# A change to a kernel

A Trainium2 kernel in raw Bass. Each change is traced through the code before it is run; then its result is given, and at the end why.

## The inputs

The reference program's inputs, by name, type and shape:

~~~text
x: float32 [128, 64, 128]
ctx_1024: float32 [128, 64, 128]
L0_xattn_sa_wq: float32 [128, 128]
L0_xattn_sa_bq: float32 [128]
L0_xattn_sa_wk: float32 [128, 128]
L0_xattn_sa_bk: float32 [128]
L0_xattn_sa_wv: float32 [128, 128]
L0_xattn_sa_bv: float32 [128]
L0_xattn_sa_wo: float32 [128, 128]
L0_xattn_sa_bo: float32 [128]
L0_xattn_ca_wq: float32 [128, 128]
L0_xattn_ca_bq: float32 [128]
L0_xattn_ca_wk: float32 [128, 128]
L0_xattn_ca_bk: float32 [128]
L0_xattn_ca_wv: float32 [128, 128]
L0_xattn_ca_bv: float32 [128]
L0_xattn_ca_wo: float32 [128, 128]
L0_xattn_ca_bo: float32 [128]
L0_xattn_ln1_g: float32 [128]
L0_xattn_ln1_b: float32 [128]
L0_xattn_ln2_g: float32 [128]
L0_xattn_ln2_b: float32 [128]
L0_xattn_ln3_g: float32 [128]
L0_xattn_ln3_b: float32 [128]
L0_xattn_router_w: float32 [128, 8]
L0_xattn_router_b: float32 [8]
L0_xattn_e_w1: float32 [8, 128, 512]
L0_xattn_e_b1: float32 [8, 512]
L0_xattn_e_w2: float32 [8, 512, 128]
L0_xattn_e_b2: float32 [8, 128]
L1_xattn_wq: float32 [128, 128]
L1_xattn_bq: float32 [128]
L1_xattn_wk: float32 [128, 128]
L1_xattn_bk: float32 [128]
L1_xattn_wv: float32 [128, 128]
L1_xattn_bv: float32 [128]
L1_xattn_wo: float32 [128, 128]
L1_xattn_bo: float32 [128]
L1_xattn_ln1_g: float32 [128]
L1_xattn_ln1_b: float32 [128]
L1_xattn_ln2_g: float32 [128]
L1_xattn_ln2_b: float32 [128]
L1_xattn_w1: float32 [128, 512]
L1_xattn_b1: float32 [512]
L1_xattn_w2: float32 [512, 128]
L1_xattn_b2: float32 [128]
~~~

## The kernel

This version passes the check below. Parts that the changes do not touch are left out, as marked.

~~~python
from contextlib import ExitStack
import concourse.bass as bass
from concourse import mybir
F32 = mybir.dt.float32
BF16 = mybir.dt.bfloat16
ALU = mybir.AluOpType
ACT = mybir.ActivationFunctionType
AX = mybir.AxisListType
P = 128
D = 128
NBATCH, SEQ = 128, 64
T = NBATCH * SEQ
# ... lines 13 to 16 left out
GP = GT // P
NG = T // GT
# ... lines 19 to 21 left out
SCALE = float(HD) ** -0.5
EPS = 1e-5
I32, U32 = mybir.dt.int32, mybir.dt.uint32
TT = T // P
TU = 8
# ... lines 27 to 32 stand in the diff
RT = 1024
RB = 4
MASKED = -1.0e30
def beyond(count, least):
    return not isinstance(count, int) or count > least
def before(count, end):
    return not isinstance(count, int) or count < end
# ... lines 40 to 43 left out
    def sb(self, name, shape, dt=F32):
        return self.ctx.enter_context(self.nc.sbuf_tensor(self.prefix + name, shape, dt))
    def ps(self, name, shape, dt=F32):
        return self.ctx.enter_context(self.nc.psum_tensor(self.prefix + name, shape, dt))
    def sem(self, name):
        self.sems.append(self.ctx.enter_context(self.nc.semaphore(self.prefix + name)))
        return self.sems[-1]
# ... lines 51 to 61 left out
def over_groups(eng, step, peeled=1, tail=1):
# ... lines 63 to 69 left out
class LayerNorm:
    def __init__(self, n, name, y, gain, shift, consts):
        self.y, self.gain, self.shift, self.consts = y, gain, shift, consts
        self.tick = n.sb(name + "_tick", [1, 1])
# ... lines 74 to 84 left out
        self.rstd_ready = n.sem(name + "_rstd_ready")
        self.nb_ready = n.sem(name + "_nb_ready")
# ... lines 87 to 89 left out
    def dve_statistics(self, dve, g, u, k, y_ready, count):
        dve.wait_ge(y_ready, count)
# ... lines 92 to 94 left out
    def dve_moments(self, dve, g, u, k):
        dve.wait_ge(self.stats_ready, g + 1)
        if beyond(k, 0):
            dve.wait_ge(self.nb_ready, g - 1)
# ... lines 99 to 102 left out
    def pool_rstd(self, pool, g, u, k):
# ... lines 104 to 107 left out
        pool.tensor_tensor(self.rstd[:, u, :], self.mv[:, u, :, 1], self.consts.eps[:, 0:GP],
                           ALU.add).then_inc(self.var_ready, 1)
        pool.wait_ge(self.var_ready, g + 1)
        pool.tensor_tensor(self.rstd[:, u, :], self.rstd[:, u, :], self.consts.minus_half[:, 0:GP],
                           ALU.pow).then_inc(self.rstd_ready, 1)
        pool.wait_ge(self.rstd_ready, g + 1)
        pool.tensor_tensor(self.nb[:, u, :], self.neg[:, u, :], self.rstd[:, u, :], ALU.mult).then_inc(
            self.nb_ready, 1)
    def act_scale(self, act, g, u, k):
        act.wait_ge(self.nb_ready, g + 1)
# ... lines 118 to 123 left out
    def pool_gain(self, pool, g, u, k, free):
# ... lines 125 to 127 left out
        pool.tensor_tensor(self.zg[:, u], self.z[:, u], gain, ALU.mult).then_inc(self.zg_ready, 1)
        pool.wait_ge(self.zg_ready, g + 1)
        free(g, u, k)
        pool.tensor_tensor(self.out[:, :, :], self.zg[:, u], shift, ALU.add).then_inc(self.out_ready, 1)
def load_constants(nc, n, c, w):
# ... lines 133 to 139 left out
    c.eps = n.sb("eps", [P, 3 * GP])
# ... lines 141 to 169 left out
    with nc.psum_tensor("bias_gain", [P, 3], F32) as bg, nc.Block() as block:
        @block.sync
        def _(sp):
            for name, t in c.mat.items():
                sp.dma_start(t[:, :], dram[name]).then_inc(ld, 16)
            for name, t in c.col.items():
                sp.dma_start(t[:, :], dram[name].rearrange("(p o) -> p o", o=1)).then_inc(ld, 16)
            for name, t in c.row.items():
                sp.dma_start(t[:, :], dram[name].rearrange("(o d) -> o d", o=1).broadcast_to([P, D])).then_inc(ld, 16)
            sp.dma_start(c.rw[:, :], dram["rw"]).then_inc(ld, 16)
            sp.dma_start(c.rb[:, :], dram["rb"].rearrange("(o d) -> o d", o=1).broadcast_to([P, E])).then_inc(ld, 16)
            sp.wait_ge(ld, 16 * nloads)
        @block.tensor
        def _(pe):
            pe.wait_ge(ld, 16 * nloads)
            for i, name in enumerate(("q", "k", "v")):
                mm = pe.matmul(bg[:, i:i + 1], c.mat["l1_w" + name][:, :], c.col["l1_ln1_b"][:, 0:1],
                               start=True, stop=True)
            mm.then_inc(shifted, 1)
        @block.gpsimd
        def _(pool):
            pool.memset(c.minus_half[:, :], -0.5)
            pool.memset(c.minus_one[:, :], -1.0)
            pool.memset(c.eps[:, :], EPS)
            pool.iota(c.rowi[:, :], [[0, 1]], base=0, channel_multiplier=1).then_inc(made, 1)
            pool.iota(c.coli[:, :], [[1, SEQ]], base=0, channel_multiplier=0).then_inc(made, 1)
            pool.iota(c.headi[:, :, :], [[1, H], [0, HD]], base=0, channel_multiplier=0).then_inc(made, 1)
            pool.memset(c.ident[:, :], 0.0).then_inc(made, 1)
            pool.wait_ge(made, 4)
            pool.affine_select(out=c.ident[:, :], in_=c.ident[:, :], compare_op=ALU.not_equal, fill=1.0, base=0,
                               pattern=[[-1, P]], channel_multiplier=1).then_inc(made, 1)
        @block.vector
        def _(dve):
# ... lines 203 to 237 left out
            for i, name in enumerate(("q", "k", "v")):
                bias = c.col["l1_b" + name]
                dve.tensor_tensor(bias[:, :], bias[:, :], bg[:, i:i + 1], ALU.add).then_inc(shifted, 1)
# ... lines 241 to 243 left out
def attention_phase(nc, c, tag, layer, q_src, kv_src, x_src, out_tok, out_tr, causal, gain, shift, store_y):
# ... lines 245 to 247 left out
    with ExitStack() as ctx:
# ... lines 249 to 287 left out
        xb_ready, y_ready = n.sem("xb_ready"), n.sem("y_ready")
# ... lines 289 to 292 left out
        with nc.Block() as block:
            @block.sync
            def _(sp):
                def load_q(g):
                    if beyond(g, 0):
                        sp.wait_ge(q_ready, g)
                    sp.dma_start(qx[:, :], q_src[:, bass.ts(g, GT)]).then_inc(in_q, 16)
                def load_k(g):
                    if beyond(g, 0):
                        sp.wait_ge(k_ready, g)
                    sp.dma_start(kx[:, :], kv_src[:, bass.ts(g, GT)]).then_inc(in_k, 16)
                def load_v(g):
                    if beyond(g, 0):
                        sp.wait_ge(v_ready, g)
                    sp.dma_start(vin[:, :], kv_src[:, bass.ts(g, GT)]).then_inc(in_v, 16)
                def load_x(g, u, k):
                    if beyond(k, 0):
                        sp.wait_ge(xb_ready, g - 1)
                    sp.dma_start(xr[:, u], x_v[bass.ds(g, 1)].rearrange("o p t d -> p (o t) d")).then_inc(in_x[u], 16)
                def store(g, u):
                    if store_y:
                        sp.wait_ge(y_ready, g + 1)
# ... lines 315 to 318 left out
                    sp.dma_start(tok_v[bass.ds(g, 1)].rearrange("o p t d -> p (o t) d"), src).then_inc(
                        tok_out[u], 16)
                    sp.wait_ge(xt_ready, g + 1)
                    sp.dma_start(out_tr[:, bass.ts(g, GT)], xt[:, u, :]).then_inc(tr_out[u], 16)
# ... lines 323 to 330 left out
                def step(g, u, k, first, last):
                    if before(g, NG - 2):
                        load_q(g + 2)
                        if before(g, NG - 3):
                            load_k(g + 3)
                    if not last:
                        load_v(g + 1)
                    if before(g, NG - 2):
                        load_x(g + 2, u, k + 1)
                    if beyond(k, 0):
                        store(g - 2, u)
# ... lines 342 to 348 left out
            def _(pe):
                def scores(g, h):
# ... lines 351 to 355 left out
                    for b in range(QB):
                        t = SEQ * (QB * h + b)
                        for r in range(4):
                            rows = slice(32 * r, 32 * r + 32)
# ... lines 360 to 362 left out
                    if causal:
                        for f in range(2):
                            for r in range(4):
                                rows = slice(32 * r, 32 * r + 32)
# ... lines 367 to 440 left out
                def step(g, last):
# ... lines 442 to 444 left out
                    if not last:
                        if beyond(g, 1):
                            pe.wait_ge(y_ready, g - 1)
# ... lines 448 to 465 left out
                    else:
                        pe.wait_ge(y_ready, g - 1)
# ... lines 468 to 488 left out
                pe.wait_ge(y_ready, NG - 1)
# ... lines 490 to 493 left out
                pe.wait_ge(y_ready, NG)
                turn_x(NG - 1)
            @block.scalar
            def _(act):
# ... lines 498 to 507 left out
                def copy_v(g):
# ... lines 509 to 511 left out
                    for j in range(2):
                        half = slice(64 * j, 64 * j + 64)
# ... lines 514 to 579 left out
            def _(dve):
# ... lines 581 to 596 left out
                def normalise(g, h, u, k):
# ... lines 598 to 602 left out
                    dve.tensor_tensor(ot[:, GT // 2 * h:GT // 2 * h + GT // 2], ps_o[:, GT // 2:GT], ov[:, h, :],
                                      ALU.mult).then_inc(ot_ready, 1)
                def residual(g, u, k):
# ... lines 606 to 609 left out
                    dve.tensor_tensor(y[:, u], ps_g[:, :].rearrange("p (t d) -> p t d", t=GP), xb[:, u],
                                      ALU.add).then_inc(y_ready, 1)
# ... lines 612 to 618 left out
                dve.tensor_tensor(bob[:, :], ps_g[:, 0:D], bo[:, :], ALU.add).then_inc(bob_ready, 1)
# ... lines 620 to 658 left out
            def _(pool):
                def mask_k(g, h, u):
# ... lines 661 to 665 left out
                    for j in range(2):
                        ins = pool.tensor_tensor(kb[:, j, cols], kt[:, u, cols],
                                                 c.side[:, 2 + j:3 + j].broadcast_to([P, GT // 2]), ALU.mult)
                    ins.then_inc(kb_ready, 1)
                def mask_q(g, h, u):
# ... lines 671 to 675 left out
                    for a in range(2):
                        ins = pool.tensor_tensor(qb[:, QB * h:QB * h + QB, a, :],
# ... lines 678 to 680 left out
                def spread(quad, h):
# ... lines 682 to 684 left out
                    pool.tensor_tensor(rcx[:, h], rc[:, h, None, :].broadcast_to([P, QB, SEQ]),
                                       c.own[:, :, None].broadcast_to([P, QB, SEQ]), ALU.mult).then_inc(rcx_ready, 1)
                def add_bias(g, u, k):
                    pool.wait_ge(in_x[u], 16 * (k + 1))
                    if beyond(k, 0):
                        pool.wait_ge(y_ready, g - 1)
                    pool.tensor_tensor(xb[:, u], xr[:, u], bob[:, None, :].broadcast_to([P, GP, D]),
                                       ALU.add).then_inc(xb_ready, 1)
# ... lines 693 to 701 left out
                def step(g, u, k, first, last):
                    if not first:
                        spread(g * 2 - 2, 0)
                    if beyond(k, 0):
                        ln.pool_rstd(pool, g - 2, u, k - 1)
                    if not last:
                        mask_q(g + 1, 0, 1 - u)
                        mask_q(g + 1, 1, 1 - u)
                        mask_k(g + 1, 1, 1 - u)
                    if beyond(k, 0):
                        ln.pool_gain(pool, g - 2, u, k - 1, out_free)
                    if not first:
                        spread(g * 2 - 1, 1)
                    add_bias(g, u, k)
                    if before(g, NG - 2):
                        mask_k(g + 2, 0, u)
# ... lines 718 to 725 left out
def route_phase(nc, c, r, tag, xt_src, experts):
    with ExitStack() as ctx:
        n = Names(nc, ctx, tag)
        rx = n.sb("rx", [P, RB, RT])
        ps_l = n.ps("ps_l", [P, TT, E])
        ps_rank = n.ps("ps_rank", [P, TT, E])
        ps_tot = n.ps("ps_tot", [P, TT, E])
        ps_tok = n.ps("ps_tok", [P, NT])
        w = {m: n.sb("w_" + m, [P, TT, E]) for m in ("lg", "sh", "ex", "p", "eq", "key", "m1", "rest", "m2", "both",
                                                     "slot")}
        v = {m: n.sb("v_" + m, [P, TT]) for m in ("mx", "sum", "inv", "p1", "k1", "p2", "k2", "dp", "ed", "den")}
        order = n.sb("order", [P, TT, E])
        tot = n.sb("tot", [P, E, TT])
        keep = n.sb("keep", [P, E, TT])
        above = n.sb("above", [P, E, TT])
        start = n.sb("start", [P, E, TT])
        ce = {m: n.sb("ce_" + m, [P, E]) for m in ("rows", "tiles", "end", "base", "one")}
        cei = n.sb("cei", [P, E], I32)
        sloti = n.sb("sloti", [P, 2, TT], I32)
        rowi = n.sb("rowi", [P, 2, 2, TT], I32)
        rowf = n.sb("rowf", [P, 2, 2, TT])
        slotf = n.sb("slotf", [P, 2, TT])
        tri = n.sb("tri", [P, P])
        ones = n.sb("ones", [P, P])
        numi = n.sb("numi", [P, NT], I32)
# ... lines 751 to 756 stand in the diff
        row_hot = n.sb("row_hot", [P, HOT, P])
        tile_hot = n.sb("tile_hot", [P, HOT, NT])
        in_r = [n.sem(f"in_r{i}") for i in range(RB)]
        lg_ready, made, chain, work_ready = n.sem("lg_ready"), n.sem("made"), n.sem("chain"), n.sem("work_ready")
        exp_done, both_ready, rank_ready = n.sem("exp_done"), n.sem("both_ready"), n.sem("rank_ready")
        hot_ready, hot_used = n.sem("hot_ready"), n.sem("hot_used")
        with nc.Block() as block:
            @block.sync
            def _(sp):
                def load(g, u):
                    if beyond(g, RB - 1):
                        sp.wait_ge(lg_ready, g - RB + 1)
                    sp.dma_start(rx[:, u, :], xt_src[:, bass.ts(g, RT)]).then_inc(in_r[u], 16)
                for u in range(RB):
                    load(u, u)
                with sp.Fori(1, T // RT // RB) as k:
                    for u in range(RB):
                        load(k * RB + u, u)
                sp.dma_start(r.experts[:, :, W1:W1 + FF], experts[0].rearrange("e p f -> p e f")).then_inc(
                    r.loaded, 16)
                sp.dma_start(r.experts[:, :, B1:B1 + FC], experts[1].rearrange("p (e c) -> p e c", e=E)).then_inc(
                    r.loaded, 16)
                for e in range(E):
                    sp.dma_start(r.experts[:, e, W2:W2 + FF].rearrange("p (c d) -> p c d", c=FC),
                                 experts[2][e].rearrange("(c p) d -> p c d", p=P)).then_inc(r.loaded, 16)
                sp.dma_start(r.experts[:, :, B2:B2 + D], experts[3].rearrange("(o e) d -> o e d", o=1).broadcast_to(
                    [P, E, D])).then_inc(r.loaded, 16)
            @block.tensor
            def _(pe):
# ... lines 786 to 799 left out
                def hot(m, s, first, last):
                    pe.wait_ge(hot_ready, m + 1)
                    pe.matmul(ps_tok[:, :], row_hot[:, s, :], tile_hot[:, s, :], start=first,
                              stop=last).then_inc(hot_used, 1)
# ... lines 804 to 811 left out
            def _(act):
                act.wait_ge(work_ready, 1)
                act.activation(w["ex"][:, :, :], w["sh"][:, :, :], ACT.Exp).then_inc(exp_done, 1)
                act.wait_ge(work_ready, 2)
                act.activation(v["ed"][:, :], v["dp"][:, :], ACT.Exp).then_inc(exp_done, 1)
            @block.vector
            def _(dve):
                steps = [0]
                def linked(ins):
                    steps[0] += 1
                    ins.then_inc(chain, 1)
                    dve.wait_ge(chain, steps[0])
# ... lines 824 to 830 left out
                dve.wait_ge(lg_ready, T // RT)
# ... lines 832 to 851 left out
                dve.tensor_tensor(w["both"][:, :, :], w["m1"][:, :, :], w["m2"][:, :, :], ALU.add).then_inc(
# ... lines 853 to 855 left out
                linked(dve.tensor_scalar(v["den"][:, :], v["ed"][:, :], 1.0, None, ALU.add))
                linked(dve.reciprocal(r.weight[:, 0, :], v["den"][:, :]))
                dve.tensor_tensor(r.weight[:, 1, :], v["ed"][:, :], r.weight[:, 0, :], ALU.mult)
                dve.wait_ge(rank_ready, 1)
                linked(dve.tensor_copy(tot[:, :, :], ps_tot[:, :, :].rearrange("p t e -> p e t")))
                linked(dve.tensor_tensor_scan(above[:, :, :].rearrange("p e t -> p (e t)"),
                                              keep[:, :, :].rearrange("p e t -> p (e t)"),
                                              tot[:, :, :].rearrange("p e t -> p (e t)"), 0.0, ALU.mult, ALU.add))
                linked(dve.tensor_scalar(ce["rows"][:, :], above[:, :, TT - 1], float(P - 1), None, ALU.add))
                linked(dve.tensor_copy(cei[:, :], ce["rows"][:, :]))
                linked(dve.tensor_scalar(cei[:, :], cei[:, :], 7, None, ALU.logical_shift_right))
                linked(dve.tensor_copy(ce["tiles"][:, :], cei[:, :]))
                linked(dve.tensor_tensor_scan(ce["end"][:, :], ce["one"][:, :], ce["tiles"][:, :], 0.0, ALU.mult,
                                              ALU.add))
                linked(dve.tensor_tensor(ce["base"][:, :], ce["end"][:, :], ce["tiles"][:, :], ALU.subtract))
                linked(dve.tensor_scalar(ce["base"][:, :], ce["base"][:, :], float(P), None, ALU.mult))
                linked(dve.tensor_tensor(start[:, :, :], above[:, :, :], tot[:, :, :], ALU.subtract))
                linked(dve.tensor_tensor(start[:, :, :], start[:, :, :],
                                         ce["base"][:, :, None].broadcast_to([P, E, TT]), ALU.add))
                linked(dve.tensor_tensor(w["slot"][:, :, :], ps_rank[:, :, :],
                                         start[:, :, :].rearrange("p e t -> p t e"), ALU.add))
                for choice, m_n in enumerate(("m1", "m2")):
# ... lines 878 to 884 stand in the diff
                tile_of = rowf[:, 0].rearrange("p c t -> p (c t)")
                row_of = rowf[:, 1].rearrange("p c t -> p (c t)")
                linked(dve.tensor_tensor(after[:, :, :], num[0:1, :, None].broadcast_to([1, NT, E]),
                                         ce["end"][0:1, None, :].broadcast_to([1, NT, E]), ALU.is_ge))
                linked(dve.tensor_reduce(expf[:, :], after[:, :, :], AX.X, ALU.add))
                linked(dve.tensor_scalar(expf[:, :], expf[:, :], float(E - 1), None, ALU.min))
                dve.tensor_copy(r.expert[:, :], expf[:, :])
                def hot(m, s, early):
                    if not early:
                        dve.wait_ge(hot_used, m - HOT + 1)
# ... lines 895 to 909 stand in the diff
                pool.wait_ge(made, 1)
                pool.iota(toki[:, :], [[P, TT]], base=0, channel_multiplier=1).then_inc(made, 1)
                pool.memset(ones[:, :], 1.0)
                pool.memset(ce["one"][:, :], 1.0)
                pool.memset(tri[:, :], 1.0)
                pool.memset(keep[:, :, :], 1.0).then_inc(made, 1)
                pool.wait_ge(made, 3)
                pool.memset(keep[:, :, 0:1], 0.0).then_inc(made, 1)
                pool.wait_ge(made, 4)
                pool.affine_select(out=tri[:, :], in_=tri[:, :], compare_op=ALU.is_gt, fill=0.0, base=0,
                                   pattern=[[1, P]], channel_multiplier=-1).then_inc(made, 1)
        n.clear()
def mlp_phase(nc, c, tag, xt_src, x_src, w1_dram, b1_dram, w2_dram, b2, out_tok):
    with ExitStack() as ctx:
# ... lines 924 to 937 left out
        y_out = [n.sem(f"y_out{i}") for i in range(2)]
        h_ready, hid_ready, o_ready = n.sem("h_ready"), n.sem("hid_ready"), n.sem("o_ready")
        used, xb_ready, y_ready = n.sem("hid_used"), n.sem("xb_ready"), n.sem("y_ready")
        x_v = x_src.rearrange("(g t p) d -> g p t d", t=GP, p=P)
        out_v = out_tok.rearrange("(g t p) d -> g p t d", t=GP, p=P)
        with nc.Block() as block:
            @block.sync
            def _(sp):
# ... lines 946 to 948 left out
                def load(g, u, k):
# ... lines 950 to 952 left out
                    sp.dma_start(xt[:, u, :], xt_src[:, bass.ts(g, GT)]).then_inc(in_t[u], 16)
                    sp.dma_start(xr[:, u], x_v[bass.ds(g, 1)].rearrange("o p t d -> p (o t) d")).then_inc(in_x[u], 16)
                def step(g, u, k, first, last):
                    if not first and not last:
                        load(g + 1, 1 - u, k if u == 0 else k + 1)
                    sp.wait_ge(y_ready, g + 1)
                    sp.dma_start(out_v[bass.ds(g, 1)].rearrange("o p t d -> p (o t) d"), y[:, u]).then_inc(
                        y_out[u], 16)
# ... lines 961 to 963 left out
                for u in range(2):
                    sp.wait_ge(y_out[u], 16 * (NG // 2))
            @block.tensor
            def _(pe):
# ... lines 968 to 976 left out
                def down(g, u, k, f):
                    m = g * FC + f
                    pe.wait_ge(hid_ready, m + 1)
                    if f == 0 and beyond(k, 0):
                        pe.wait_ge(y_ready, g - 1)
# ... lines 982 to 985 left out
                def step(g, u, k, first, last):
                    for f in range(FC):
                        if f < FC - 1:
                            up(g, u, k, f + 1)
                        elif not last:
                            up(g + 1, 1 - u, k if u == 0 else k + 1, 0)
                        down(g, u, k, f)
# ... lines 993 to 995 left out
            def _(act):
                act.wait_ge(ld, 48)
                def step(g, u, k, first, last):
                    for f in range(FC):
                        m = g * FC + f
                        act.wait_ge(h_ready, m + 1)
                        if beyond(m, 1):
                            act.wait_ge(used, m - 1)
                        act.activation(hid[:, f % 2, :], ps_h[f % 2][:, :], ACT.Gelu,
                                       bias=b1[:, f:f + 1]).then_inc(hid_ready, 1)
                over_groups(act, step)
            @block.vector
            def _(dve):
                def step(g, u, k, first, last):
                    dve.wait_ge(used, FC * (g + 1))
                    dve.wait_ge(xb_ready, g + 1)
                    if beyond(k, 0):
                        dve.wait_ge(y_out[u], 16 * k)
                    dve.tensor_tensor(y[:, u], ps_y[u][:, :, :], xb[:, u], ALU.add).then_inc(y_ready, 1)
                over_groups(dve, step)
            @block.gpsimd
            def _(pool):
                def step(g, u, k, first, last):
                    pool.wait_ge(in_x[u], 16 * (k + 1))
                    if beyond(k, 0):
                        pool.wait_ge(y_ready, g - 1)
                    pool.tensor_tensor(xb[:, u], xr[:, u], b2[:, None, :].broadcast_to([P, GP, D]),
                                       ALU.add).then_inc(xb_ready, 1)
                over_groups(pool, step)
        n.clear()
def over_tiles(eng, step):
    for s in range(TU):
        step(s, s, 0, True, False)
    with eng.Fori(1, NT // TU - 1) as q:
        for s in range(TU):
            step(q * TU + s, s, q, False, False)
    for s in range(TU):
        step(NT - TU + s, s, NT // TU - 1, False, True)
# ... lines 1034 to 1041 stand in the diff
        hb = n.sb("hb", [P, 2, FC, P])
        hg = n.sb("hg", [P, 2, FC, P])
        y = n.sb("y", [P, TU, D])
        ps_x = [n.ps(f"ps_x{i}", [P, P]) for i in range(2)]
        ps_h = [n.ps(f"ps_h{i}", [P, FC, P]) for i in range(HB)]
        ps_y = [n.ps(f"ps_y{i}", [P, D]) for i in range(2)]
        xg_in = [n.sem(f"xg_in{i}") for i in range(TU)]
        y_out = [n.sem(f"y_out{i}") for i in range(TU)]
        copied, turned, xt_ready, wt_ready = n.sem("copied"), n.sem("turned"), n.sem("xt_ready"), n.sem("wt_ready")
        h_ready, hb_ready, hg_ready = n.sem("h_ready"), n.sem("hb_ready"), n.sem("hg_ready")
        down_ready, y_ready = n.sem("down_ready"), n.sem("y_ready")
# ... lines 1053 to 1082 stand in the diff
                    pe.wait_ge(xg_in[s], 16 * (q + 1))
                    if beyond(i, 1):
                        pe.wait_ge(xt_ready, i - 1)
                    pe.transpose(ps_x[s % 2][:, :], xg[:, s, :], c.ident[:, :]).then_inc(turned, 1)
# ... lines 1087 to 1095 left out
                def down(i, s):
                    pe.wait_ge(hg_ready, i + 1)
                    if beyond(i, 1):
                        pe.wait_ge(y_ready, i - 1)
# ... lines 1100 to 1103 left out
                def step(i, s, q, first, last):
                    if inside(s, last, 3):
                        turn(i + 3, (s + 3) % TU, q + (s + 3) // TU)
                    if inside(s, last, 2):
                        up(i + 2, (s + 2) % TU)
                    down(i, s)
# ... lines 1110 to 1116 left out
            def _(act):
                def copy_x(i, s):
                    act.wait_ge(turned, i + 1)
                    if beyond(i, HB - 1):
                        act.wait_ge(h_ready, i - HB + 1)
                    act.activation(xt[:, s % HB, :], ps_x[s % 2][:, :], ACT.Copy).then_inc(xt_ready, 1)
                def step(i, s, q, first, last):
                    if inside(s, last, 3):
                        copy_x(i + 3, (s + 3) % TU)
                    act.wait_ge(hb_ready, i + 1)
                    if beyond(i, 1):
                        act.wait_ge(down_ready, i - 1)
                    act.activation(hg[:, s % 2], hb[:, s % 2], ACT.Gelu).then_inc(hg_ready, 1)
                for s in range(3):
                    copy_x(s, s)
                over_tiles(act, step)
            @block.vector
            def _(dve):
                def weights(i, s):
                    e = dve.value_load(r.expert[0:1, bass.ds(i, 1)], min_val=0, max_val=E - 1)
                    if beyond(i, HB - 1):
                        dve.wait_ge(y_ready, i - HB + 1)
                    dve.tensor_copy(wt[:, s % HB, None, :], r.experts[:, bass.ds(e, 1), :]).then_inc(wt_ready, 1)
                def bias_up(i, s):
# ... lines 1141 to 1144 left out
                    dve.tensor_tensor(hb[:, s % 2], ps_h[s % HB][:, :, :],
                                      wt[:, s % HB, B1:B1 + FC][:, :, None].broadcast_to([P, FC, P]), ALU.add).then_inc(hb_ready, 1)
                def bias_down(i, s, q):
                    dve.wait_ge(down_ready, i + 1)
                    if beyond(q, 0):
                        dve.wait_ge(y_out[s], 16 * q)
                    dve.tensor_tensor(y[:, s, :], ps_y[s % 2][:, :], wt[:, s % HB, B2:B2 + D],
                                      ALU.add).then_inc(y_ready, 1)
                def step(i, s, q, first, last):
                    if not first or s > 0:
                        bias_down(i - 1, (s - 1) % TU, q if s > 0 else q - 1)
                    if inside(s, last, 1):
                        bias_up(i + 1, (s + 1) % TU)
                    if inside(s, last, 3):
                        weights(i + 3, (s + 3) % TU)
# ... lines 1160 to 1163 left out
                over_tiles(dve, step)
                bias_down(NT - 1, TU - 1, NT // TU - 1)
        n.clear()
def combine_phase(nc, c, r, tag, x_src, rows, ctx_src, x3_out, z4t_out, ct_out):
    with ExitStack() as ctx:
        n = Names(nc, ctx, tag)
# ... lines 1170 to 1183 stand in the diff
        fac = n.sb("fac", [P, 3, 3 * GP])
        rstd = n.sb("rstd", [P, 2, 3 * GP])
        nb = n.sb("nb", [P, 2, 3 * GP])
        z3 = n.sb("z3", [P, 2, GP, D])
# ... lines 1188 to 1194 left out
        ps_c = [n.ps(f"ps_c{i}", [P, GT]) for i in range(2)]
        in_x = [n.sem(f"in_x{i}") for i in range(2)]
        in_c = [n.sem(f"in_c{i}") for i in range(2)]
        yg_in = [n.sem(f"yg_in{i}") for i in range(2)]
# ... lines 1199 to 1210 stand in the diff
        z4t_ready, zct_ready = n.sem("z4t_ready"), n.sem("zct_ready")
        def tokens(ap, g):
            return ap.rearrange("(g t p) d -> g p t d", t=GP, p=P)[bass.ds(g, 1)].rearrange("o p t d -> p (o t) d")
        def over_steps(eng, step):
# ... lines 1215 to 1217 left out
        with nc.Block() as block:
            @block.sync
            def _(sp):
                def load_x(g, u, k):
                    if beyond(k, 0):
# ... lines 1223 to 1228 stand in the diff
                    sp.dma_start(cx[:, u], tokens(ctx_src, g)).then_inc(in_c[u], 16)
                def step(g, u, k, first, last):
                    more = before(g, NG - 1) and not first
                    if more:
                        load_x(g + 1, 1 - u, k if u == 0 else k + 1)
                    if not first and before(g, NG + 1):
                        sp.wait_ge(x3_ready, g)
                        sp.dma_start(tokens(x3_out, g - 1), x3[:, 1 - u]).then_inc(x3_stored[1 - u], 16)
                    if more:
                        load_c(g + 1, 1 - u, k if u == 0 else k + 1)
                    if beyond(k, 0):
                        sp.wait_ge(z4t_ready, g - 1)
                        sp.dma_start(z4t_out[:, bass.ts(g - 2, GT)], z4t[:, u, :]).then_inc(z4_stored[u], 16)
                    if not first and before(g, NG + 1):
                        sp.wait_ge(zct_ready, g)
                        sp.dma_start(ct_out[:, bass.ts(g - 1, GT)], zct[:, 1 - u, :]).then_inc(zc_stored[1 - u], 16)
                for g in range(2):
                    load_x(g, g, 0)
                    load_c(g, g, 0)
                over_steps(sp, step)
                for u in range(2):
# ... lines 1250 to 1289 stand in the diff
                    if beyond(k, 0):
                        pe.wait_ge(z4_ready, g - 1)
                        if beyond(k, 1):
                            pe.wait_ge(z4t_ready, g - 3)
                        for t in range(GP):
                            tr = pe.transpose(ps_4[u][:, P * t:P * t + P], z4[:, u, t, :], c.ident[:, :])
                        tr.then_inc(t4_ready, 1)
                    if not first and before(g, NG + 1):
                        pe.wait_ge(zc_ready, g)
                        if beyond(g, 2):
                            pe.wait_ge(zct_ready, g - 2)
                        for t in range(GP):
                            tr = pe.transpose(ps_c[1 - u][:, P * t:P * t + P], zc[:, 1 - u, t, :], c.ident[:, :])
                        tr.then_inc(tc_ready, 1)
                over_steps(pe, step)
            @block.scalar
            def _(act):
# ... lines 1307 to 1311 left out
                def step(g, u, k, first, last):
                    kp = k if u == 1 else k - 1
                    if not first:
                        act.wait_ge(nb_ready, g)
# ... lines 1316 to 1338 left out
                    if before(g, NG + 1):
                        act.wait_ge(mv_ready, g + 1)
                        if beyond(k, 0):
                            act.wait_ge(rstd_ready, g - 1)
                        act.activation(std[:, u], mv[:, u, :, 1], ACT.Sqrt, bias=c.eps[:, 0:1]).then_inc(
                            std_ready, 1)
                over_steps(act, step)
            @block.vector
            def _(dve):
                def var_of(u):
                    return mv[:, u, :, 1]
                def gain_own(g, u):
                    dve.wait_ge(z3_ready, g + 1)
                    dve.tensor_tensor(zg3[:, u], z3[:, u], c.row["ln3_g"][:, None, :].broadcast_to([P, GP, D]),
                                      ALU.mult).then_inc(zg3_ready, 1)
                def shift_own(g, u, k):
# ... lines 1355 to 1358 left out
                    dve.tensor_tensor(x3[:, u], zg3[:, u], c.row["ln3_b"][:, None, :].broadcast_to([P, GP, D]),
                                      ALU.add).then_inc(x3_ready, 1)
                def step(g, u, k, first, last):
                    kp = k if u == 1 else k - 1
                    add = before(g, NG)
                    if not first:
                        dve.wait_ge(std_ready, g)
                        if beyond(g, 2):
# ... lines 1367 to 1373 stand in the diff
                            ins = dve.scalar_tensor_tensor(y1[:, u, t, :], yg[:, u, 0, t, :], wt[:, u, 0, t:t + 1],
                                                           xr[:, u, t, :], ALU.mult, ALU.add)
                            if t == GP - 1:
                                ins.then_inc(y1_ready, 1)
# ... lines 1378 to 1380 left out
                        if t == 0:
                            dve.scalar_tensor_tensor(fac[:, 0, :], var_of(1 - u), EPS, guess[:, :],
                                                     ALU.add, ALU.mult).then_inc(newton, 1)
                        elif t == 1:
                            dve.tensor_tensor(fac[:, 1, :], fac[:, 0, :], guess[:, :], ALU.mult).then_inc(newton, 1)
                        elif t == 2:
                            dve.tensor_scalar(fac[:, 2, :], fac[:, 1, :], -0.5, 1.5, ALU.mult, ALU.add).then_inc(
                                newton, 1)
                        else:
                            dve.tensor_tensor(rstd[:, 1 - u], guess[:, :], fac[:, 2, :], ALU.mult).then_inc(
                                rstd_ready, 1)
                    if not first:
                        dve.wait_ge(rstd_ready, g)
                        dve.scalar_tensor_tensor(nb[:, 1 - u], mv[:, 1 - u, :, 0], -1.0, rstd[:, 1 - u],
                                                 ALU.mult, ALU.mult).then_inc(nb_ready, 1)
                    if not before(g, NG + 1):
                        return
                    if add:
# ... lines 1399 to 1404 left out
                        for t in range(GP):
                            ins = dve.scalar_tensor_tensor(y[:, u, t, :], yg[:, u, 1, t, :], wt[:, u, 1, t:t + 1],
                                                           y1[:, u, t, :], ALU.mult, ALU.add)
                        ins.then_inc(y_ready, 1)
                    if not first:
                        gain_own(g - 1, 1 - u)
                    if add:
                        dve.wait_ge(y_ready, g + 1)
# ... lines 1413 to 1421 left out
                    dve.memset(tick[:, :], 0.0)
                    for which in range(3):
                        if (which == NEXT and first) or (which != NEXT and not add):
# ... lines 1425 to 1428 left out
                dve.memset(mv[:, 0, GP * NEXT:GP * NEXT + GP, :], 1.0).then_inc(set_up, 1)
                dve.wait_ge(set_up, 1)
                over_steps(dve, step)
        n.clear()
def build(nc, d, out):
    def scratch(name, shape):
        return nc.dram_tensor(name, shape, F32).ap()
    x1, x1t = scratch("x1", (T, D)), scratch("x1t", (D, T))
    x2, x2t = scratch("x2", (T, D)), scratch("x2t", (D, T))
# ... lines 1438 to 1452 stand in the diff
        attention_phase(nc, c, "sa_", "sa", d["xt"], d["xt"], d["x"], x1, x1t, True,
                        c.row["ln1_g"], c.row["ln1_b"], False)
        attention_phase(nc, c, "ca_", "ca", x1t, d["ctxt"], x1, x2, x2t, False,
                        c.row["ln2_g"], c.row["ln2_b"], False)
        route_phase(nc, c, r, "rt_", x2t, (d["e_w1"], d["e_b1"], d["e_w2"], d["e_b2"]))
        expert_phase(nc, c, r, "ex_", x2, rows)
        combine_phase(nc, c, r, "cb_", x2, rows, d["ctx"], x3, z3t, ctxzt)
# ... lines 1460 to 1494 left out
~~~

## The check

Each version is built for the chip and then run in the instruction-level simulator with its race detector on. The run must end, and the outputs must be finite and agree with the reference within bounds. A version can fail by a data race, a semaphore race, a deadlock, NaN or inf, wrong values, a read of memory that it has not written, or a refusal by the build. The simulator fills memory that was never written with NaN and refuses most reads of bytes that still belong to an earlier tile.

## Change 1, to the kernel above

~~~diff
--- before.py
+++ after.py
@@ -27,6 +27,7 @@
 NT = -(-(2 * T // P + E - 1) // TU) * TU
 HOT = 4
 HB = 4
+AHEAD = 5
 W1, B2 = 0, FF
 B1, W2 = FF + D, FF + D + FC
 W = W2 + FF
@@ -751,6 +752,8 @@
         num = n.sb("num", [P, NT])
         toki = n.sb("toki", [P, TT], I32)
         tok = n.sb("tok", [P, TT])
+        empty, spare, fromf = n.sb("empty", [P, NT]), n.sb("spare", [P, NT]), n.sb("fromf", [P, NT])
+        fromi = n.sb("fromi", [P, NT], I32)
         after = n.sb("after", [1, NT, E])
         expf = n.sb("expf", [1, NT])
         tok2 = n.sb("tok2", [P, 2 * TT])
@@ -878,7 +881,6 @@
                     linked(dve.tensor_tensor(w["eq"][:, :, :], w[m_n][:, :, :], w["slot"][:, :, :], ALU.mult))
                     linked(dve.tensor_reduce(slotf[:, choice, :], w["eq"][:, :, :], AX.X, ALU.add))
                 linked(dve.tensor_copy(sloti[:, :, :], slotf[:, :, :]))
-                dve.tensor_copy(r.slot[:, :, :], sloti[:, :, :])
                 dve.tensor_scalar(rowi[:, 0], sloti[:, :, :], 7, None, ALU.logical_shift_right)
                 linked(dve.tensor_scalar(rowi[:, 1], sloti[:, :, :], P - 1, None, ALU.bitwise_and))
                 linked(dve.tensor_copy(rowf[:, :, :, :], rowi[:, :, :, :]))
@@ -895,15 +897,25 @@
                     dve.tensor_scalar(row_hot[:, s, :], num[:, 0:P], row_of[:, bass.ds(m, 1)], None, ALU.is_equal)
                     return dve.tensor_scalar(tile_hot[:, s, :], num[:, :], tile_of[:, bass.ds(m, 1)],
                                              tok2[:, bass.ds(m, 1)], ALU.is_equal, ALU.mult).then_inc(hot_ready, 1)
-                linked(dve.tensor_copy(tok2[:, 0:TT], tok[:, :]))
-                linked(dve.tensor_copy(tok2[:, TT:2 * TT], tok[:, :]))
+                for choice in range(2):
+                    linked(dve.tensor_scalar(tok2[:, TT * choice:TT * choice + TT], tok[:, :],
+                                             float(T * choice + 1), None, ALU.add))
                 for s in range(HOT):
                     hot(s, s, True)
                 with dve.Fori(1, 2 * TT // HOT) as q:
                     for s in range(HOT):
                         hot(q * HOT + s, s, False)
                 dve.wait_ge(hot_used, 2 * TT)
-                dve.tensor_copy(r.token[:, :], ps_tok[:, :])
+                dve.tensor_scalar(empty[:, :], ps_tok[:, :], 0.0, None, ALU.is_equal)
+                dve.tensor_scalar(spare[:, :], num[:, :], float(P), tok[:, 0:1], ALU.mult, ALU.add)
+                linked(dve.tensor_scalar(fromf[:, :], ps_tok[:, :], float(T - 1), None, ALU.add))
+                dve.tensor_copy(fromi[:, :], fromf[:, :])
+                linked(dve.scalar_tensor_tensor(spare[:, :], spare[:, :], float(2 * T + 1), empty[:, :],
+                                                ALU.add, ALU.mult))
+                dve.tensor_scalar(fromi[:, :], fromi[:, :], T - 1, None, ALU.bitwise_and)
+                linked(dve.scalar_tensor_tensor(spare[:, :], ps_tok[:, :], -1.0, spare[:, :], ALU.add, ALU.add))
+                dve.tensor_copy(r.dest[:, :], spare[:, :])
+                dve.tensor_copy(r.token[:, :], fromi[:, :])
             @block.gpsimd
             def _(pool):
                 pool.iota(numi[:, :], [[1, NT]], base=0, channel_multiplier=0).then_inc(made, 1)
@@ -1034,8 +1046,9 @@
 def expert_phase(nc, c, r, tag, x_src, out_rows):
     with ExitStack() as ctx:
         n = Names(nc, ctx, tag)
-        ti = n.sb("ti", [P, TU], U32)
-        tick = n.sb("tick", [1, 1])
+        ti = n.sb("ti", [P, 2, TU], U32)
+        di = n.sb("di", [P, 2, TU], U32)
+        tick = n.sb("tick", [1, 2 * TU + 1])
         xg = n.sb("xg", [P, TU, D])
         xt = n.sb("xt", [P, HB, P])
         wt = n.sb("wt", [P, HB, W])
@@ -1053,30 +1066,54 @@
         def inside(s, last, ahead):
             return not last or s + ahead < TU
         with nc.Block() as block:
-            @block.sync
-            def _(sp):
-                def step(i, s, q, first, last):
-                    sp.wait_ge(y_ready, i + 1)
-                    sp.dma_start(out_rows[bass.ts(i, P), :], y[:, s, :]).then_inc(y_out[s], 16)
-                over_tiles(sp, step)
-                for s in range(TU):
-                    sp.wait_ge(y_out[s], 16 * (NT // TU))
             @block.gpsimd
             def _(pool):
-                def copy_number(i, s):
-                    pool.tensor_copy(ti[:, s:s + 1], r.token[:, bass.ds(i, 1)]).then_inc(copied, 1)
-                def step(i, s, q, first, last):
-                    if not first or s == TU - 1:
-                        pool.wait_ge(turned, i + 2 - TU)
-                    pool.wait_ge(copied, i + 1)
-                    pool.tensor_tensor(tick[:, :], c.eps[0:1, 0:1], c.eps[0:1, 0:1], ALU.add)
-                    if inside(s, last, 1):
-                        copy_number(i + 1, (s + 1) % TU)
+                def copy_numbers(q, half):
+                    pool.tensor_copy(ti[:, half, :], r.token[:, bass.ts(q, TU)])
+                    pool.tensor_copy(di[:, half, :], r.dest[:, bass.ts(q, TU)]).then_inc(copied, 1)
+                def tick_over(s):
+                    pool.tensor_tensor(tick[:, s:s + 1], c.eps[0:1, 0:1], c.eps[0:1, 0:1], ALU.add)
+                def gather(s, half):
                     pool.indirect_dma_start(
                         out=xg[:, s, :], out_offset=None, in_=x_src,
-                        in_offset=bass.IndirectOffsetOnAxis(ap=ti[:, s:s + 1], axis=0)).then_inc(xg_in[s], 16)
-                copy_number(0, 0)
-                over_tiles(pool, step)
+                        in_offset=bass.IndirectOffsetOnAxis(ap=ti[:, half, s:s + 1], axis=0)).then_inc(xg_in[s], 16)
+                def scatter(s, half):
+                    pool.indirect_dma_start(
+                        out=out_rows, out_offset=bass.IndirectOffsetOnAxis(ap=di[:, half, s:s + 1], axis=0),
+                        in_=y[:, s, :], in_offset=None).then_inc(y_out[s], 16)
+                def pass_over(q, half, last):
+                    for s in range(TU):
+                        i = q * TU + s
+                        ahead = (s + AHEAD) % TU
+                        following = s + AHEAD >= TU
+                        if not (following and last):
+                            if following or beyond(q, 0):
+                                pool.wait_ge(turned, i + AHEAD - TU + 1)
+                            if s + AHEAD == TU:
+                                pool.wait_ge(copied, q + 2)
+                        if s + AHEAD == TU - 1 and beyond(q, 0) and not last:
+                            for m in range(TU):
+                                pool.wait_ge(y_out[m], 16 * q)
+                        pool.wait_ge(y_ready, i + 1)
+                        tick_over(TU + s if last else s)
+                        if not (following and last):
+                            gather(ahead, 1 - half if following else half)
+                        scatter(s, half)
+                        if s + AHEAD == TU - 1 and not last:
+                            copy_numbers(q + 1, 1 - half)
+                copy_numbers(0, 0)
+                pool.wait_ge(copied, 1)
+                tick_over(2 * TU)
+                for s in range(AHEAD):
+                    gather(s, 0)
+                pass_over(0, 0, False)
+                with pool.Fori(0, (NT // TU - 3) // 2) as q2:
+                    for half in range(2):
+                        pass_over(q2 * 2 + 1 + half, 1 - half, False)
+                pass_over(NT // TU - 2, (NT // TU - 2) % 2, False)
+                pass_over(NT // TU - 1, (NT // TU - 1) % 2, True)
+                for s in range(TU):
+                    pool.wait_ge(y_out[s], 16 * (NT // TU))
             @block.tensor
             def _(pe):
                 def turn(i, s, q):
@@ -1170,14 +1207,12 @@
         OWN, NEXT, CTX = range(3)
         xr = n.sb("xr", [P, 2, GP, D])
         cx = n.sb("cx", [P, 2, GP, D])
-        sl = n.sb("sl", [P, 2, 2, GP], U32)
         wt = n.sb("wt", [P, 2, 2, GP])
         yg = n.sb("yg", [P, 2, 2, GP, D])
         y1 = n.sb("y1", [P, 2, GP, D])
         y = n.sb("y", [P, 2, GP, D])
         stats = n.sb("stats", [P, 2, 3, GP, 6])
         tick = n.sb("tick", [1, 1])
-        tick_pool = n.sb("tick_pool", [1, 1])
         mv = n.sb("mv", [P, 2, 3 * GP, 2])
         std = n.sb("std", [P, 2, 3 * GP])
         guess = n.sb("guess", [P, 3 * GP])
@@ -1199,12 +1234,11 @@
         x3_stored = [n.sem(f"x3_stored{i}") for i in range(2)]
         z4_stored = [n.sem(f"z4_stored{i}") for i in range(2)]
         zc_stored = [n.sem(f"zc_stored{i}") for i in range(2)]
-        copied, set_up = n.sem("copied"), n.sem("set_up")
+        set_up = n.sem("set_up")
         y1_ready, y_ready, stats_ready, mv_ready = n.sem("y1_ready"), n.sem("y_ready"), n.sem("stats_ready"), n.sem(
             "mv_ready")
         newton = n.sem("newton")
-        std_ready, rstd_ready, nb_ready, ticked = n.sem("std_ready"), n.sem("rstd_ready"), n.sem("nb_ready"), n.sem(
-            "ticked")
+        std_ready, rstd_ready, nb_ready = n.sem("std_ready"), n.sem("rstd_ready"), n.sem("nb_ready")
         z3_ready, zg3_ready, x3_ready = n.sem("z3_ready"), n.sem("zg3_ready"), n.sem("x3_ready")
         z4_ready, zc_ready = n.sem("z4_ready"), n.sem("zc_ready")
         t4_ready, tc_ready = n.sem("t4_ready"), n.sem("tc_ready")
@@ -1223,6 +1257,9 @@
                         sp.wait_ge(y_ready, g - 1)
                     sp.dma_start(wt[:, u], r.weight[:, :, bass.ts(g, GP)]).then_inc(in_x[u], 16)
                     sp.dma_start(xr[:, u], tokens(x_src, g)).then_inc(in_x[u], 16)
+                    for choice in range(2):
+                        sp.dma_start(yg[:, u, choice], tokens(rows[T * choice:T * choice + T, :], g)).then_inc(
+                            yg_in[u], 16)
                 def load_c(g, u, k):
                     if beyond(k, 0):
                         sp.wait_ge(zc_ready, g - 1)
@@ -1250,40 +1287,6 @@
                     sp.wait_ge(x3_stored[u], 16 * (NG // 2))
                     sp.wait_ge(z4_stored[u], 16 * (NG // 2))
                     sp.wait_ge(zc_stored[u], 16 * (NG // 2))
-            @block.gpsimd
-            def _(pool):
-                def copy_rows(g, u):
-                    pool.tensor_copy(sl[:, u], r.slot[:, :, bass.ts(g, GP)]).then_inc(copied, 1)
-                def fetch(g, u):
-                    for choice in range(2):
-                        for t in range(GP):
-                            pool.indirect_dma_start(
-                                out=yg[:, u, choice, t, :], out_offset=None, in_=rows,
-                                in_offset=bass.IndirectOffsetOnAxis(ap=sl[:, u, choice, t:t + 1], axis=0)).then_inc(
-                                    yg_in[u], 16)
-                def tick():
-                    pool.tensor_tensor(tick_pool[:, :], c.eps[0:1, 0:1], c.eps[0:1, 0:1], ALU.add).then_inc(ticked, 1)
-                def step(g, u, k, first, last):
-                    fetch(g + 1, 1 - u)
-                    if before(g, NG - 2):
-                        if not first:
-                            pool.wait_ge(ticked, 2 * g)
-                        pool.wait_ge(y_ready, g + 1)
-                        tick()
-                        copy_rows(g + 2, u)
-                        pool.wait_ge(ticked, 2 * g + 1)
-                        pool.wait_ge(copied, g + 3)
-                        tick()
-                copy_rows(0, 0)
-                copy_rows(1, 1)
-                pool.wait_ge(copied, 2)
-                fetch(0, 0)
-                for g in range(2):
-                    step(g, g, 0, g == 0, False)
-                with pool.Fori(1, NG // 2 - 1) as k:
-                    for u in range(2):
-                        step(k * 2 + u, u, k, False, False)
-                step(NG - 2, 0, NG // 2 - 1, False, True)
             @block.tensor
             def _(pe):
                 def step(g, u, k, first, last):
@@ -1367,7 +1370,7 @@
                             dve.wait_ge(zc_ready, g - 2)
                         dve.reciprocal(guess[:, :], std[:, 1 - u]).then_inc(newton, 1)
                     if add and before(g, NG + 1):
-                        dve.wait_ge(yg_in[u], 16 * 2 * GP * (k + 1))
+                        dve.wait_ge(yg_in[u], 32 * (k + 1))
                         dve.wait_ge(in_x[u], 32 * (k + 1))
                     for t in range(GP):
                         if add:
@@ -1438,15 +1441,15 @@
     x3, z3t = scratch("x3", (T, D)), scratch("z3t", (D, T))
     x4, x4t = scratch("x4", (T, D)), scratch("x4t", (D, T))
     ctxzt = scratch("ctxzt", (D, T))
-    rows = scratch("rows", (NT * P, D))
+    rows = scratch("rows", (2 * T + NT * P, D))
     with ExitStack() as ctx:
         n = Names(nc, ctx, "")
         c = Consts()
         load_constants(nc, n, c, d)
         r = Consts()
         r.weight = n.sb("weight", [P, 2, TT])
-        r.slot = n.sb("slot", [P, 2, TT], U32)
         r.token = n.sb("token", [P, NT], U32)
+        r.dest = n.sb("dest", [P, NT], U32)
         r.expert = n.sb("expert", [1, NT], I32)
         r.experts = n.sb("experts", [P, E, W])
         r.loaded = n.sem("experts_loaded")
~~~

### Trace

1. The diff, hunk by hunk.
- Constants: adds `AHEAD = 5`.
- Route allocations: SBUF `empty`, `spare`, `fromf` (F32) and `fromi` (I32), each [P, NT].
- Route DVE: the copy into `r.slot` is removed.
- Route DVE: `tok2` becomes `tok + T*choice + 1`. After `hot_used`, nine DVE instructions read `ps_tok`, `num` and `tok` and write `r.dest` and `r.token`, with three new `chain` links.
- Expert allocations: `ti` and `di` are [P, 2, TU], `tick` is [1, 17].
- Expert phase: the SP store block is removed. Pool gathers `xg` five tiles ahead and scatters `y` through `di`, using `copied`, `turned`, `y_ready`, `xg_in`, `y_out`.
- Combine: `sl`, `tick_pool`, `copied` and `ticked` are removed.
- Combine SP: `load_x` loads `yg[:, u, choice]` directly on `yg_in[u]`.
- Combine: the Pool block is removed and the DVE wait becomes `32 * (k + 1)`.
- Build: `rows` has `2*T + NT*P` rows, and `r.dest` replaces `r.slot`.

2. Values. T = 8192, TT = 64. A filled slot of `ps_tok` holds v = token + 8192·choice + 1, in 1..16384, and an empty slot holds 0. `fromi` = (v + 8191) & 8191: v = 1 gives 0, v = 8193 gives 16384 & 8191 = 0, and v = 0 gives 8191, a valid row of `x2`. `tok[:, 0]` comes from `toki` with `channel_multiplier=1`, so it is p (the copy is left out). An empty slot at tile j gets 128j + p + 16385 − 1 = 2T + 128j + p, unique and below `2*T + NT*P`. A filled slot gets v − 1. All values are below 2^24, and every row 0..2T−1 is written once. Each DVE instruction takes at most one PSUM tensor input, which is legal.

3. Links in the new DVE tail, named in order: a `empty`, b `spare`, c `fromf` (linked), d `fromi` copy, e `spare` (linked), f `fromi` and-mask, g `spare` (linked), h `r.dest`, i `r.token`. Does each read follow a waited increment? d reads `fromf` after c's link. e reads a's and b's outputs after the same link. f reads and rewrites `fromi` after e's link, which is later than d. g follows e's link, and h and i follow g's link. The Trainium skill, "PSUM — Partial Sum Buffer", gives the VectorE queue as strict FIFO, so each link stands behind the unlinked instruction before it. Every read-after-write in the tail has a wait between producer and reader.

4. The removed `r.slot` copy only read `sloti`. The `rowi` instructions still follow `linked(dve.tensor_copy(sloti...))`.

5. `copied`. The prologue copy gives 1. In pass q the copy for q+1 is issued at s = 2 and gives q+2, and s = 3 (`s + AHEAD == TU`) waits for `q + 2` before the first gather through half `1 - half`. The last pass neither copies nor waits. Halves: pass 0 uses 0, the loop runs passes 1 and 2 with halves 1 and 0, and so half = q mod 2. The loop covers passes 1..NT/TU−3 only if NT/TU is odd. NT = 8·ceil((127 + E)/8), which is 136 for E from 2 to 9, giving 17 passes: the loop covers 1..14, then 15 and 16 follow. E is left out.

6. Overwrite of `xg[:, ahead]`. At step i the gather fetches tile i+5 into the slot of tile i−3, whose transpose raises `turned` to i−2. The wait is `i + AHEAD - TU + 1` = i−2. At q = 0, s = 3, slot 0 is refilled with tile 8 after `turned >= 1`. At the end, pass 16, s = 2 fetches tile 135 after `turned >= 128`, the transpose of tile 127. The count is exact.

7. Is there a cycle? Pool step i waits for `y_ready >= i+1`, then gathers tile i+5. DVE `bias_down(i)` needs `down(i)`. PE step i runs `turn(i+3)` before `down(i)`, and tile i+3 was gathered at Pool step i−2, or in the prologue for tiles 0..4. `bias_down(i)` also waits `y_out[s] >= 16*q`, the scatter at Pool step i−8. Pool at pass q, s = 2 waits on the scatters of pass q−1, all already issued. Every wait points to an earlier step.

8. Overwrite of `di[:, 1-half]` at pass q, s = 2. Its readers are the eight scatters of pass q−1, closed by `pool.wait_ge(y_out[m], 16 * q)` for all m. At that point `y_out[0]` and `y_out[1]` may already reach 16(q+1). Can the later scatter fill the count? Scatter (q, s) follows `y_ready`, whose `bias_down` waited `y_out[s] >= 16*q`, so one DMA is in flight per semaphore.

9. Overwrite of `ti[:, 1-half]` at pass q, s = 2. Its readers are the gathers of tiles 8(q−1)..8q−1. For q = 1 the last is tile 7, issued at step 2. At step i = 10 Pool waits `turned >= 8`, the transpose of tile 7, which waited `xg_in[7] >= 16`. Earlier tiles were awaited by PE in the turns before it. The margin is zero, and the wait covers the last reader.

10. `copy_numbers` increments only on the `di` copy. Does that cover `ti`? The Trainium skill, "GPSIMD Engine Reference", warns that consecutive Pool instructions do not hold the cores together, but each core takes its share in order and completion needs all eight. Completion of the `di` copy therefore follows every core's `ti` writes.

11. `tick_over` in the repeated passes writes `tick[:, s]` once per pass, without its own increment. Between the write in pass q and the write in pass q+1 lies `wait_ge(copied, q + 2)` for s ≤ 2, since the copy is issued after the tick at s = 2. For s ≥ 3, the wait for `q + 3` at s = 3 of pass q+1 covers the copy issued after those ticks. The last pass, which has no such wait, writes columns 8..15, and the prologue writes column 16. All are inside [1, 17], and `c.eps` is written in `load_constants`.

12. Scatters into `rows`. Indices are unique by step 2, as the Trainium skill, "DMA: Bandwidth & Descriptors", requires within one DMA. Different scatters also hit disjoint rows. How the race detector sizes the destination of an indirect write, by index or by the whole of `out_rows`, the Trainium skill does not say. The final waits `16 * (NT // TU)` = 272 match 17 scatters per slot.

13. Combine. Two DMAs per load on `yg_in[u]` give 32(k+1), matching the DVE wait. The overwrite of `yg[:, u]` for group g follows `sp.wait_ge(y_ready, g - 1)`, raised by the last `y` instruction of group g−2, after the `y1` reads. That wait also keeps the next load out of the count. The removed Pool waits guarded only `sl`, `tick_pool` and `yg`. Only rows below 2T are read, and all of them are written.

14. Weighing. No fault is certain on the printed lines. The riskiest new access is the rewrite of `ti[:, 1-half]`, closed by `pool.wait_ge(turned, i + AHEAD - TU + 1)`. Open risks, in order: unordered scatters into `rows` being counted as overlapping, a refusal by the build of a new operand form, and a parity of NT/TU other than odd. The forecast is a pass.

Verdict before the run: it passes the check (chance of passing: 66 in 100).

### Result

The version passed the check. It also gave the right result on a Trainium2 chip.

## Why change 1 passed

A near version failed with a data race:

~~~text
RaceCondition: Single-core race (core 0)
WRITE(rows) without proper synchronization with prior op WRITE(rows) that updates ex_y_out3 to 272, but this WRITE only waited on ex_y_out3 >= 256. Both are SDMA packets (numbered per (queue, engine) ring, over the whole run, in the order their producers registered them): prior is packets on SWDGE queue 0 (qPoolDynamic) engines 4,5,6,7,8,9,10,11,12,13,14,15 (#267 on engine 0); current is packets on SWDGE queue 0 (qPoolDynamic) engines 0,1,2,3,4,5,6,7,8,9,10,11,12,13,14,15 (#268 on engine 0): the two DMAs spray these bytes over their engines differently (or the simulator does not know which eng [cut]
[cut]
~~~

From that version to this one:

~~~diff
--- before.py
+++ after.py
@@ -753,6 +753,6 @@
         toki = n.sb("toki", [P, TT], I32)
         tok = n.sb("tok", [P, TT])
-        desti = n.sb("desti", [P, NT], I32)
-        fromf = n.sb("fromf", [P, NT])
+        empty, spare, fromf = n.sb("empty", [P, NT]), n.sb("spare", [P, NT]), n.sb("fromf", [P, NT])
+        fromi = n.sb("fromi", [P, NT], I32)
         after = n.sb("after", [1, NT, E])
         expf = n.sb("expf", [1, NT])
@@ -907,10 +907,14 @@
                         hot(q * HOT + s, s, False)
                 dve.wait_ge(hot_used, 2 * TT)
-                linked(dve.tensor_copy(desti[:, :], ps_tok[:, :]))
-                dve.tensor_copy(r.dest[:, :], desti[:, :])
+                dve.tensor_scalar(empty[:, :], ps_tok[:, :], 0.0, None, ALU.is_equal)
+                dve.tensor_scalar(spare[:, :], num[:, :], float(P), tok[:, 0:1], ALU.mult, ALU.add)
                 linked(dve.tensor_scalar(fromf[:, :], ps_tok[:, :], float(T - 1), None, ALU.add))
-                linked(dve.tensor_copy(desti[:, :], fromf[:, :]))
-                linked(dve.tensor_scalar(desti[:, :], desti[:, :], T - 1, None, ALU.bitwise_and))
-                dve.tensor_copy(r.token[:, :], desti[:, :])
+                dve.tensor_copy(fromi[:, :], fromf[:, :])
+                linked(dve.scalar_tensor_tensor(spare[:, :], spare[:, :], float(2 * T + 1), empty[:, :],
+                                                ALU.add, ALU.mult))
+                dve.tensor_scalar(fromi[:, :], fromi[:, :], T - 1, None, ALU.bitwise_and)
+                linked(dve.scalar_tensor_tensor(spare[:, :], ps_tok[:, :], -1.0, spare[:, :], ALU.add, ALU.add))
+                dve.tensor_copy(r.dest[:, :], spare[:, :])
+                dve.tensor_copy(r.token[:, :], fromi[:, :])
             @block.gpsimd
             def _(pool):
@@ -1255,5 +1259,5 @@
                     sp.dma_start(xr[:, u], tokens(x_src, g)).then_inc(in_x[u], 16)
                     for choice in range(2):
-                        sp.dma_start(yg[:, u, choice], tokens(rows[1 + T * choice:1 + T * choice + T, :], g)).then_inc(
+                        sp.dma_start(yg[:, u, choice], tokens(rows[T * choice:T * choice + T, :], g)).then_inc(
                             yg_in[u], 16)
                 def load_c(g, u, k):
@@ -1438,5 +1442,5 @@
     x4, x4t = scratch("x4", (T, D)), scratch("x4t", (D, T))
     ctxzt = scratch("ctxzt", (D, T))
-    rows = scratch("rows", (2 * T + 1, D))
+    rows = scratch("rows", (2 * T + NT * P, D))
     with ExitStack() as ctx:
         n = Names(nc, ctx, "")
~~~

The exposed place is the scatter into `rows`. In the last pass Pool never waits on `y_out[m]` between scatters, and the `y_out[s]` wait in `bias_down` reaches no later than the previous scatter of the same slot, so neighbouring scatters are in flight together. They are safe only if their rows are disjoint.

The near version copied `ps_tok` unchanged, through `desti`, into `r.dest`. Every empty slot holds 0, so all of them aimed at row 0 of `rows`, sized `2 * T + 1`. The message names two writes of `rows`: the earlier raises `ex_y_out3` to 272, the 17th scatter of slot 3 (tile 131), and the later had seen only 256. The later is likely the scatter of slot 4. Filled slots hold distinct values from 1 up, so row 0 is the only row that two scatters can share.

The passing version gives each empty slot its own row: `spare` is 128j + p, `float(2 * T + 1)` is added under the `empty` mask, and the `-1.0` step yields 2T + 128j + p, inside `2 * T + NT * P`. Filled slots get v − 1, once each.

The rule comes from the Trainium skill, "DMA: Bandwidth & Descriptors": sharing a queue does not order two DMAs, and indices within one scatter must be unique. The message bears out the first part. The near version on a chip is not run.

The trace in hindsight. Steps 2 and 12 decided it: the empty slots get unique rows 2T + 128j + p, so scatters that nothing orders write disjoint rows. 

The result settles the three doubts of step 14. The detector did not count disjoint scatters into `rows` as overlapping, the build took the new operand forms, and NT/TU is odd, since with an even count the skipped pass would leave Pool waiting on `turned` for good. The 272 in the message shows at least 17 passes, which fits the count of step 5. Step 14 ranked the `ti` rewrite as the riskiest access; the near version failed at the scatter into `rows`. Step 2 rested on the left-out copy of `toki` into `tok`, step 5 on the left-out E, and step 7 on left-out PE prologue lines.

To carry over. When a direct store becomes an indirect scatter with several scatters in flight, compute the destination index of the padding slots as well as the filled ones. Check that every index is unique within a DMA and across DMAs that no semaphore wait separates, and that the tensor is sized for the spare rows.
